# A change to a kernel

A Trainium2 kernel in raw Bass. Each change is traced through the code before it is run; then its result is given, and at the end why.

## The inputs

From the reference program:

~~~python
kernel_name = 'mk_xattn_ffn_d1_seqx_r8_ec91f8'
~~~

The reference program's inputs, by name, type and shape:

~~~text
x: float32 [8, 128, 512]
ctx_4096: float32 [8, 128, 512]
L0_xattn_Wq: float32 [512, 512]
L0_xattn_bq: float32 [512]
L0_xattn_Wk: float32 [512, 512]
L0_xattn_bk: float32 [512]
L0_xattn_Wv: float32 [512, 512]
L0_xattn_bv: float32 [512]
L0_xattn_interference: float32 [16, 4, 4]
L0_xattn_amp: float32 [1]
L0_xattn_Wo: float32 [512, 512]
L0_xattn_bo: float32 [512]
L0_ffn_W_gate: float32 [1376, 512]
L0_ffn_W_up: float32 [1376, 512]
L0_ffn_W_down: float32 [512, 1376]
~~~

## The kernel

This version passes the check below. Parts that the changes do not touch are left out, as marked.

~~~python
import concourse.bass as bass
from concourse import mybir
from contextlib import ExitStack
F32 = mybir.dt.float32
F32R = mybir.dt.float32r
ACT = mybir.ActivationFunctionType
ALU = mybir.AluOpType
AX = mybir.AxisListType
P = 128
B, S, D = 8, 128, 512
H, M, DK = 16, 4, 8
KB = D // P
GH = H // KB
F = 1376
FB = -(-F // P)
EPS = 1e-5
PARTS = 3
ROWS = M * PARTS * DK
PER = 3
REG = -(-H // PER)
LAG_B = 12
LAG_V = LAG_B + 2
HALF = H // 2
KST = 3
PTN = 3
# ... lines 26 to 56 stand in the diff
        for c in range(2):
            place(t + region_last((RC, REG)[c] - 1) + LAG_V + 2, "norm_out", b, c)
        place(t + 33, "oT", b)
        place(t + 35, "out", b)
        place(t + 37, "norm2", b)
# ... lines 62 to 73 stand in the diff
    ACTED = {j: n + 1 for n, j in enumerate(j for j in every if j[0] in ON_ACT or j[:2] == ("proj", VW))}
    DONE = {j: n + 1 for n, j in enumerate(
        j for j in order if j[0] not in ("shift", "biasT", "norm_out") and j[:2] != ("proj", VW))}
    with ExitStack() as ctx:
        sem = lambda n: ctx.enter_context(nc.semaphore(n))
        scr = nc.dram_tensor("stack_scratch", [2, 2, M, PARTS, DK, H, S], F32, kind="Internal").ap()
        x2d = nc.dram_tensor("x2_scratch", [2, P, KB, B * S], F32, kind="Internal").ap()
        x1d = nc.dram_tensor("x1_scratch", [B, S, D], F32, kind="Internal").ap()
        PS = ctx.enter_context(nc.psum_tensor("PS", [P, 8, 512], F32))
        def alloc(stack):
            return lambda n, s, d=F32: stack.enter_context(nc.sbuf_tensor(n, s, d))
        sb = alloc(ctx)
        ident = sb("ident", [P, P])
        neghalf = sb("neghalf", [P, 1])
        one = ExitStack()
        sb = alloc(one)
# ... lines 90 to 115 stand in the diff
        mask64 = sb("mask64", [64, M])
        sel = sb("sel", [64, HALF, P], F32R)
        Vpad = [sb(f"Vpad{i}", [P, H, M, 32]) for i in range(2)]
        xin = sb("xin", [P, D])
        xres = sb("xres", [P, D])
        cin = sb("cin", [P, KB, S])
# ... lines 122 to 127 left out
        xTH = sb("xTH", [P, KB, S], F32R)
        xTL = sb("xTL", [P, KB, S], F32R)
        kq = sb("kq", [P, D])
        kqH = [sb(f"kqH{w}", [P, M, S], F32R) for w in range(2)]
        kqL = [sb(f"kqL{w}", [P, M, S], F32R) for w in range(2)]
# ... lines 133 to 138 stand in the diff
        on = sb("on", [P, D])
        oTH = sb("oTH", [P, KB, S], F32R)
        oTL = sb("oTL", [P, KB, S], F32R)
# ... lines 142 to 147 left out
        sb = alloc(two)
        fin = [[sb(f"fin{i}{k}", [P, D]) for k in range(3)] for i in range(2)]
        gH, gL, uH, uL, dH, dL = fw = [[] for _ in range(6)]
        def block_of_weights(j):
            for k, name in enumerate(("gH", "gL", "uH", "uL", "dH", "dL")):
                fw[k].append(sb(f"{name}{j}", [P, D], F32R))
# ... lines 154 to 168 stand in the diff
        x_in, c_in, xres_in = sem("x_in"), sem("c_in"), sem("xres_in")
# ... lines 170 to 183 stand in the diff
        ffw_high, ffw_low = sem("ffw_high"), sem("ffw_low")
# ... lines 185 to 191 stand in the diff
        def ended(eng, *j):
            if j[0] == "norm_out":
                eng.wait_ge(on_ready, 3 * j[1] + 1 + 2 * j[2])
            elif j in DONE:
                eng.wait_ge(dve_done, DONE[j])
            else:
# ... lines 198 to 212 stand in the diff
                since(sp, ffw_low, 3 * (j - 1))
                for t, W in enumerate((WgT, WuT)):
                    sp.dma_start(fin[j % 2][t][:, 0:KB * mj].rearrange("p (k f) -> p k f", k=KB),
                                 W[:, j * P:j * P + mj].rearrange("(k p) f -> p k f", p=P)).then_inc(ffw_in[j % 2], 16)
                sp.dma_start(fin[j % 2][2][0:mj, :], WdT[j * P:j * P + mj, :]).then_inc(ffw_in[j % 2], 16)
            def load_x2(half):
                for p in range(2):
                    sp.dma_start(x2[half][p][:, :, :].bitcast(F32), x2d[p, :, :, half * TOK:half * TOK + TOK]
                                 ).then_inc(x2_in[half], 16)
# ... lines 222 to 232 stand in the diff
                    if j[0] == "stack":
                        w = j[1]
                        ended(sp, *j)
                        own = scr[w, b % 2]
                        for part, src in enumerate(((kqH, kqL, kqH), (kqH, kqH, kqL))[w]):
                            sp.dma_start(own[:, part].rearrange("m d h t -> (d h) m t"),
# ... lines 239 to 246 stand in the diff
                        sp.dma_start((Kst, Qst)[w][b % ring][:, :, :].rearrange("p h t -> p (h t)").bitcast(F32),
                                     own.rearrange("m s d h t -> (m s d) (h t)")).then_inc(stack_in[w][b % ring], 16)
                    if j[0] == "oT":
                        since(sp, x2n_ready, b)
                        since(sp, x1_written, 16 * b)
                        sp.dma_start(xres[:, :], x[b]).then_inc(xres_in, 16)
                    if j[0] == "out":
                        ended(sp, *j)
                        sp.dma_start(x1d[b], xres[:, :]).then_inc(x1_written, 16)
# ... lines 256 to 260 left out
                    if j[0] == "ffw":
                        if b == 0:
                            ended(sp, "proj", VW, B - 1)
                        load_weights(b)
                    if j[0] == "x2_load":
# ... lines 266 to 288 stand in the diff
            pool.memset(neghalf[:, :], -0.5).then_inc(pool_setup, 1)
            pool.wait_ge(pool_setup, 2)
            pool.affine_select(out=ident[:, :], in_=ident[:, :], compare_op=ALU.not_equal, fill=1.0, base=0,
                               pattern=[[-1, P]], channel_multiplier=1).then_inc(pool_setup, 1)
            for v in Vpad:
                pool.memset(v[:, :, :, :], 0.0).then_inc(pool_setup, 1)
            pool.wait_ge(pool_setup, 5)
            for v in Vpad:
                for i in range(PER):
                    pool.memset(v[:, i:H:PER, :, DK * PER + i], 1.0).then_inc(pool_setup, 1)
            def spread(w, q):
                b, u = q // KB, q % KB
                ring = (KST, 2)[w]
# ... lines 302 to 307 stand in the diff
            def power(b):
                pool.wait_ge(stat, 3 * b + 3)
                pool.tensor_tensor(rstd[:, :], ve[:, :], neghalf[:, :], ALU.pow).then_inc(rstd_ready, 1)
# ... lines 311 to 317 stand in the diff
                b, u = divmod(q, KB)
                if u == 0 and 0 < b + 1 < B:
                    power(b + 1)
                if u == 1 and 0 <= b - 2 < B:
                    power2(b - 2)
                if 0 <= q - 2 < KB * B:
                    spread(QW, q - 2)
                if q + 1 < KB * B:
                    spread(KW, q + 1)
        @block.scalar
        def _(act):
            def high(dst, src):
                act.activation(dst, src, ACT.Copy).then_inc(act_done, 1)
# ... lines 331 to 337 stand in the diff
                act.wait_ge(ffw_in[j % 2], 48 * (j // 2 + 1))
# ... lines 339 to 349 stand in the diff
                        high(WH[w][:, k, :].rearrange("p (m d h) -> p m d h", m=M, d=DK),
                             ps.rearrange("p (h d m) -> p m d h", h=H, d=DK))
                    if j[0] == "Wo":
                        act.wait_ge(w_in[3], 16)
                        high(WH[3][:, :, :], Wn[3][:, :, :])
                    if j[0] == "biasT":
                        multiplied(act, *j)
                        high(bvT[:, :, :], ps.rearrange("p (k t) -> p k t", k=KB))
                    if j[0] == "split_ctx":
                        act.wait_ge(c_in, 16 * (b + 1))
# ... lines 360 to 370 left out
                    if j[:2] == ("proj", VW):
                        multiplied(act, *j)
                        act.wait_ge(pool_setup, 11)
                        since(act, v_ready, H * (b - 1))
                        for i in range(PER):
                            last = act.activation(Vpad[b % 2][:, i:H:PER, :, DK * i:DK * i + DK],
                                                  ps.rearrange("p (m d h) -> p h m d", m=M, d=DK)[:, i:H:PER],
                                                  ACT.Copy)
                        last.then_inc(act_done, 1)
                    if j[0] == "shift":
                        _, b, half = j
# ... lines 382 to 384 left out
                        for m in range(M):
                            last = act.activation(nmbd[k % 2][:, m, :], ps[0:64, 0:S], ACT.Copy,
                                                  scale=mask64[:, m:m + 1])
                        last.then_inc(act_done, 1)
                    if j[0] == "oT":
                        multiplied(act, *j)
                        since(act, x2_written, 32 * b)
                        high(oTH[:, :, :], ps.rearrange("p (k t) -> p k t", k=KB))
                    if j[0] == "x2T":
                        multiplied(act, *j)
                        high(oTH[:, :, :], ps.rearrange("p (k t) -> p k t", k=KB))
# ... lines 396 to 401 stand in the diff
                    act.wait_ge(b_ready, e + 1)
                    since(act, v_ready, e - PTN + 1)
                    act.activation(PT[e % PTN][:, :, :], PS[:, 2 + e % 2, :].rearrange("p (m t) -> p m t", m=M),
                                   ACT.Exp, scale=DK ** -0.5).then_inc(exp_ready, 1)
                b, h = divmod(g - LAG_V - 1, H)
                if 0 <= b < B and h in [region_last(r) for r in range(REG)]:
                    r = h // PER
                    act.wait_ge(v_ready, H * b + h + 1)
# ... lines 410 to 444 stand in the diff
                                  blk[:, :].unsqueeze(2).broadcast_to([P, P // M, M]), ALU.mult).then_inc(mixed, 1)
# ... lines 446 to 456 stand in the diff
            def split_weights_low(j):
                mj = min(P, F - j * P)
                for t, (lo, hi, rows, cols) in enumerate(
                        ((gL, gH, P, KB * mj), (uL, uH, P, KB * mj), (dL, dH, mj, D))):
                    dve.wait_ge(ffw_high, 3 * j + t + 1)
                    dve.tensor_tensor(lo[j][0:rows, 0:cols], fin[j % 2][t][0:rows, 0:cols],
                                      hi[j][0:rows, 0:cols].bitcast(F32), ALU.subtract).then_inc(ffw_low, 1)
            def moments(rows, arrived, count, st, m, v, done, b):
                dve.wait_ge(arrived, count)
                dve.bn_stats(st[:, :], rows[:, :]).then_inc(done, 1)
                dve.wait_ge(done, 3 * b + 1)
# ... lines 468 to 473 stand in the diff
                    b, h = divmod(g, H)
                    dve.wait_ge(a_ready, g + 1)
                    dve.tensor_reduce(mx[:, :, h], PS[:, g % 2, :].rearrange("p (m t) -> p m t", m=M),
                                      AX.X, ALU.max, negate=True).then_inc(max_ready, 1)
                for j in at.get(g, []):
# ... lines 479 to 484 stand in the diff
                            ps.rearrange("p (h d m) -> p m d h", h=H, d=DK),
                            WH[w][:, k, :].rearrange("p (m d h) -> p m d h", m=M, d=DK)).then_inc(dve_done, 1)
                    if j[0] == "bias" and j[1] != VW:
                        multiplied(dve, *j)
                        dve.tensor_copy(bias[j[1]][:, :].rearrange("p (m d h) -> p m d h", m=M, d=DK),
                                        ps.rearrange("p (h d m) -> p m d h", h=H, d=DK)).then_inc(dve_done, 1)
                    if j == ("bias", VW):
                        multiplied(dve, *j)
                        for r in range(REG):
                            k = min(PER, H - PER * r)
                            c0 = r * PER * M * DK
                            last = dve.tensor_copy(
                                bvo[:, c0:c0 + k * M * DK].rearrange("p (m i d) -> p m i d", m=M, i=k),
                                ps[:, c0:c0 + k * M * DK].rearrange("p (i d m) -> p m i d", m=M, i=k))
                        last.then_inc(dve_done, 1)
                    if j[0] == "bias_out":
                        multiplied(dve, *j)
# ... lines 502 to 508 stand in the diff
                        moments(xin, x_in, 16 * (b + 1), stats, mv, ve, stat, b)
                    if j[:2] == ("proj", KW):
                        dve.wait_ge(rstd_ready, b + 1)
                        dve.tensor_scalar(xin[:, :], xin[:, :], mv[:, 0:1], rstd[:, 0:1],
                                          ALU.subtract, ALU.mult).then_inc(xn_ready, 1)
                    if j[0] == "proj" and j[1] != VW:
                        multiplied(dve, *j)
                        dve.tensor_tensor(kq[:, :], ps, bias[j[1]][:, :], ALU.add).then_inc(dve_done, 1)
                    if j[0] == "xT":
                        low(j, xTL[:, :, :], ps.rearrange("p (k t) -> p k t", k=KB), xTH[:, :, :]
                            ).then_inc(dve_done, 1)
                    if j[0] == "stack":
                        w = j[1]
                        low(j, kqL[w][:, :, :], ps.rearrange("p (m t) -> p m t", m=M), kqH[w][:, :, :]
                            ).then_inc(dve_done, 1)
                    if j[0] == "norm_out":
                        _, b, c = j
                        multiplied(dve, *j)
                        for r0, nr, k in (((0, RC, PER),), ((RC, REG - RC - 1, PER), (REG - 1, 1, H - PER * (REG - 1)))
# ... lines 528 to 536 left out
                            dve.tensor_tensor(
                                on[:, c0:c0 + nr * k * M * DK].rearrange("p (s i d) -> p s i d", s=nr * M, i=k),
                                cols[:, :, 0:DK * k].rearrange("p s (i d) -> p s i d", i=k),
                                sums.unsqueeze(3).broadcast_to([P, nr * M, k, DK]), ALU.mult).then_inc(on_ready, 1)
# ... lines 541 to 543 left out
                    if j[0] == "out":
                        dve.wait_ge(xres_in, 16 * (b + 1))
                        dve.tensor_tensor(xres[:, :], xres[:, :], bob[:, :], ALU.add).then_inc(resid, 1)
                        dve.wait_ge(resid, b + 1)
                        multiplied(dve, *j)
                        dve.tensor_tensor(xres[:, :], ps, xres[:, :], ALU.add).then_inc(dve_done, 1)
                        moments(xres, dve_done, DONE[j], stats2, mv2, ve2, stat2, b)
                    if j[0] == "norm2":
# ... lines 552 to 554 left out
                        dve.tensor_scalar(on[:, :], xres[:, :], mv2[:, 0:1], rstd2[:, 0:1],
                                          ALU.subtract, ALU.mult).then_inc(x2n_ready, 1)
# ... lines 557 to 562 left out
                if 0 <= b < B and h in (HALF - 1, H - 1):
                    k = 2 * b + h // HALF
                    mine = mx[:, :, h + 1 - HALF:h + 1]
                    dve.wait_ge(max_ready, g + 1)
                    if k:
                        multiplied(dve, "shift", (k - 1) // 2, (k - 1) % 2)
                    dve.tensor_copy(nm[:, :, 0, :], mine).then_inc(nm_ready, 1)
# ... lines 570 to 604 stand in the diff
                k = 0
                for i in range(n):
                    for l, r in ((0, 0), (0, 1), (1, 0)):
# ... lines 608 to 613 stand in the diff
                    if h == 0:
                        pe.wait_ge(stack_in[QW][b % 2], 16 * (b // 2 + 1))
                    if h % GH == 0:
                        pe.wait_ge(bd_built[KW], M * (g // GH + 1))
                    since(pe, max_ready, g - 1)
                    pe.matmul(PS[:, g % 2, :], Qst[b % 2][:, h, :],
                              Kbd[g // GH % 2][:, h % GH].rearrange("p m t -> p (m t)"),
# ... lines 621 to 626 stand in the diff
                    ps = PS[:, 6 + n % 2, :]
                    if n >= 2:
                        ended(pe, *order[n - 2])
                    if j[0] == "W":
                        _, w, k = j
                        pe.wait_ge(w_in[w], 16)
                        pe.wait_ge(mixed, 1 + 2 * KB)
                        for f in range(KB):
                            last = pe.matmul(ps[:, f * P:f * P + P], Wn[w][:, f, k * P:k * P + P], BD[:, f, :],
                                             start=True, stop=True)
                    if j[0] == "bias":
                        pe.wait_ge(wide, 1)
                        for f in range(KB):
                            last = pe.matmul(ps[:, f * P:f * P + P], bwide[:, j[1], f, :], BD[:, f, :],
                                             start=True, stop=True)
                    if j[0] == "biasT":
                        ended(pe, "bias", VW)
                        for k in range(KB):
                            last = pe.transpose(ps[:, k * S:k * S + S], bvo[:, k * P:k * P + P], ident[:, :])
                    if j[0] == "bias_out":
                        ended(pe, "biasT")
                        pe.wait_ge(w_in[3], 16)
                        for k in range(KB):
                            last = pe.matmul(ps, bvT[:, k, :], Wn[3][:, k, :], start=(k == 0), stop=(k == KB - 1))
                    if j[0] == "proj":
                        w = j[1]
                        if w == QW:
                            ended(pe, "xT", b)
                            X = (xTH, xTL)
                        else:
                            pe.wait_ge(low_ctx, b + 1)
                            X = (cH, cL)
                        last = product(ps, lambda p, i: X[p][:, i, :], lambda p, i: (WH, WL)[p][w][:, i, :], KB)
                    if j[0] == "xT":
                        pe.wait_ge(xn_ready, b + 1)
                        for k in range(KB):
                            last = pe.transpose(ps[:, k * S:k * S + S], xin[:, k * P:k * P + P], ident[:, :])
                    if j[0] == "stack":
                        w = j[1]
                        ended(pe, "proj", w, b)
                        for k in range(KB):
                            last = pe.transpose(ps[:, k * S:k * S + S], kq[:, k * P:k * P + P], ident[:, :])
                    if j[0] == "shift":
                        pe.wait_ge(nm_ready, 2 * (2 * j[1] + j[2]) + 2)
                        last = pe.transpose(ps[0:64, 0:S], nm[:, :, :, :].rearrange("p m s h -> p (m s h)").bitcast(F32),
                                            ident[:, :])
                    if j[0] == "norm_out":
                        _, b, c = j
                        pe.wait_ge(reg_ready, REG * b + (RC, REG)[c])
                        for r in range(*((0, RC), (RC, REG))[c]):
                            last = pe.transpose(ps[:, (r - RC * c) * P:(r - RC * c + 1) * P], reg[r][:, :], ident[:, :])
                    if j[0] == "oT":
                        pe.wait_ge(on_ready, 3 * (b + 1))
                        for k in range(KB):
                            last = pe.transpose(ps[:, k * S:k * S + S], on[:, k * P:k * P + P], ident[:, :])
                    if j[0] == "x2T":
                        pe.wait_ge(x2n_ready, b + 1)
                        for k in range(KB):
# ... lines 685 to 691 stand in the diff
                e = g - LAG_B
                if 0 <= e < B * H:
                    b, h = divmod(e, H)
                    if h == 0:
                        pe.wait_ge(stack_in[KW][b % KST], 16 * (b // KST + 1))
                    if h % GH == 0:
                        pe.wait_ge(bd_built[QW], M * (e // GH + 1))
                    if h % HALF == 0:
                        ended(pe, "shift", b, h // HALF)
                        pe.wait_ge(dve_setup, 5)
# ... lines 702 to 704 left out
                    pe.matmul(PS[:, 2 + e % 2, :], sel[:, h % HALF, :],
                              nmbd[e // HALF % 2][:, :, :].rearrange("p m t -> p (m t)"),
                              start=False, stop=True).then_inc(b_ready, 1)
                v = g - LAG_V
                if 0 <= v < B * H:
# ... lines 710 to 716 left out
                    pe.wait_ge(exp_ready, v + 1)
                    for m in range(M):
                        last = pe.matmul(PS[32 * m:32 * m + 32, 4 + rg % 2, 0:S], Vpad[b % 2][:, h, m, :],
                                         PT[v % PTN][:, m, :], start=(i == 0), stop=(h == region_last(r)),
                                         tile_position=(0, 32 * m))
                    last.then_inc(v_ready, 1)
            def down(n):
# ... lines 724 to 757 stand in the diff
    import concourse.bacc as _bacc
    from concourse import mybir as _mybir
# ... lines 760 to 787 left out
~~~

## The check

Each version is built for the chip and then run in the instruction-level simulator with its race detector on. The run must end, and the outputs must be finite and agree with the reference within bounds. A version can fail by a data race, a semaphore race, a deadlock, NaN or inf, wrong values, a read of memory that it has not written, or a refusal by the build. The simulator fills memory that was never written with NaN and refuses most reads of bytes that still belong to an earlier tile.

## Change 1, to the kernel above

~~~diff
--- before.py
+++ after.py
@@ -26,31 +26,31 @@
 TOK = 512
 KW, QW, VW = range(3)
 RC = 4
-FIRST = -17
+FIRST = -4
 EARLY = 3
+LEAD = 2
 def region_last(r):
     return min(PER * r + PER, H) - 1
 def plan():
     at = {}
     def place(step, *job):
         at.setdefault(max(step, FIRST), []).append(job)
-    for w in (KW, QW, VW):
-        for k in range(KB):
-            place(FIRST, "W", w, k)
-        place(FIRST, "bias", w)
-    place(FIRST, "Wo")
-    place(-10, "biasT")
-    place(-9, "bias_out")
+    W = lambda w: [("W", w, k) for k in range(KB)]
+    for job in (*W(KW), ("norm", 0), ("split_ctx", 0), ("bias", KW), ("proj", KW, 0), *W(QW), ("stack", KW, 0),
+                ("xT", 0), ("bias", QW), ("proj", QW, 0), *W(VW)[:2], ("stack", QW, 0), *W(VW)[2:],
+                ("proj", VW, 0), ("bias", VW), ("Wo",), ("biasT",), ("bias_out",)):
+        place(FIRST, *job)
     for b in range(B):
         t = H * (b - 1)
-        place(t - 3, "norm", b)
-        place(t, "split_ctx", b)
-        place(t + 1, "proj", KW, b)
-        place(t + 3, "xT", b)
-        place(t + 4, "stack", KW, b)
-        place(t + 6, "proj", QW, b)
-        place(t + 8, "stack", QW, b)
-        place(t + 15, "proj", VW, b)
+        if b:
+            place(t - 3, "norm", b)
+            place(t, "split_ctx", b)
+            place(t + 1, "proj", KW, b)
+            place(t + 3, "xT", b)
+            place(t + 4, "stack", KW, b)
+            place(t + 6, "proj", QW, b)
+            place(t + 8, "stack", QW, b)
+            place(t + 15, "proj", VW, b)
         t += H
         place(t + HALF + 1, "shift", b, 0)
         place(t + H + 1, "shift", b, 1)
@@ -62,12 +62,18 @@
         place(t + 38, "x2T", b)
     for j in range(EARLY):
         place(H * (B - 1) + 2 + 4 * j, "ffw", j)
-    place(H * B + LAG_B, "x2_load", 0)
+    t = H * B
+    place(t + 1, "x2_load", 0)
+    place(t + 14, "gate", 0)
+    place(t + 16, "up", 0)
+    place(t + 18, "gate", 1)
+    place(t + 20, "up", 1)
+    place(t + 23, "ffw", EARLY)
     return range(FIRST, max(at) + 1), at
 def build(nc, x, ctxT, Wq, Wk, Wv, WoT, bq, bk, bv, bo, mix, amp, WgT, WuT, WdT, out):
     steps, at = plan()
-    NO_PRODUCT = ("split_ctx", "norm", "norm2", "Wo", "ffw", "x2_load")
-    order = [j for g in steps for j in at.get(g, []) if j[0] not in NO_PRODUCT]
+    NO_BANK = ("split_ctx", "norm", "norm2", "Wo", "ffw", "x2_load", "gate", "up")
+    order = [j for g in steps for j in at.get(g, []) if j[0] not in NO_BANK]
     JOB = {j: n for n, j in enumerate(order)}
     ON_ACT = ("W", "Wo", "xT", "stack", "oT", "x2T", "split_ctx", "shift", "biasT")
     every = [j for g in steps for j in at.get(g, [])]
@@ -90,26 +96,26 @@
         WH, WL = [None] * 4, [None] * 4
         for w in range(3):
             WH[w], WL[w] = sb(f"WH{w}", [P, KB, D], F32R), sb(f"WL{w}", [P, KB, D], F32R)
+        Kbd = [sb(f"Kbd{i}", [ROWS, GH, M, S], F32R) for i in range(2)]
+        Kst = [sb("Kst0", [ROWS, H, S], F32R)]
+        Qst = [sb("Qst0", [ROWS, H, S], F32R)]
         prep = ExitStack()
         sbp = alloc(prep)
         Wn = [None] * 4
-        for w in (3, 0, 1, 2):
+        for w in (2, 3, 0, 1):
             Wn[w] = sbp(f"Wn{w}", [P, KB, D])
-        mixs = sbp("mixs", [P, KB, M])
-        amps = sbp("amps", [P, 1])
         BD = sbp("BD", [P, KB, P])
-        bcol = sbp("bcol", [P, 3, KB])
         bwide = sbp("bwide", [P, 3, KB, P])
-        blk = sbp("blk", [P, P // M])
-        selc = sbp("selc", [64, HALF])
-        bvo = sbp("bvo", [P, D])
-        bvT = sbp("bvT", [P, KB, P])
         prep.close()
-        Kbd = [sb(f"Kbd{i}", [ROWS, GH, M, S], F32R) for i in range(2)]
         Qbd = [sb(f"Qbd{i}", [ROWS, GH, M, S], F32R) for i in range(2)]
-        Kst = [sb(f"Kst{i}", [ROWS, H, S], F32R) for i in range(KST)]
-        Qst = [sb(f"Qst{i}", [ROWS, H, S], F32R) for i in range(2)]
+        Kst += [sb(f"Kst{i}", [ROWS, H, S], F32R) for i in range(1, KST)]
+        Qst += [sb("Qst1", [ROWS, H, S], F32R)]
         WH[3], WL[3] = sb("WH3", [P, KB, D], F32R), sb("WL3", [P, KB, D], F32R)
+        mixs = sb("mixs", [P, KB, M])
+        amps = sb("amps", [P, 1])
+        bcol = sb("bcol", [P, 3, KB])
+        blk = sb("blk", [P, P // M])
+        selc = sb("selc", [64, HALF])
         bias = [sb(f"bias{w}", [P, D]) for w in range(2)]
         bob = sb("bob", [P, D])
         mask96 = sb("mask96", [ROWS, M])
@@ -133,6 +139,11 @@
         mx = sb("mx", [P, M, H])
         nm = sb("nm", [P, M, 2, HALF], F32R)
         nmbd = [sb(f"nmbd{i}", [64, M, S], F32R) for i in range(2)]
+        prep = ExitStack()
+        sbp = alloc(prep)
+        bvo = sbp("bvo", [P, D])
+        bvT = sbp("bvT", [P, KB, P])
+        prep.close()
         PT = [sb(f"PT{i}", [P, M, S]) for i in range(PTN)]
         reg = [sb(f"reg{i}", [P, S]) for i in range(REG)]
         rec = sb("rec", [P, RC * M, PER])
@@ -154,15 +165,15 @@
         for j in range(EARLY):
             block_of_weights(j)
         x2 = [[sb(f"x2{p}{i}", [P, KB, TOK], F32R) for p in "HL"] for i in range(2)]
-        for j in range(EARLY, FB):
-            block_of_weights(j)
-        x1in = [sb(f"x1in{i}", [P, D]) for i in range(2)]
         th = sb("th", [P, TOK])
         hu = sb("hu", [P, TOK])
         hf = sb("hf", [P, TOK])
         hH = [sb(f"hH{i}", [P, TOK], F32R) for i in range(2)]
         hL = [sb(f"hL{i}", [P, TOK], F32R) for i in range(2)]
-        yo = [sb(f"yo{i}", [P, D]) for i in range(2)]
+        for j in range(EARLY, FB):
+            block_of_weights(j)
+        x1in = [sb(f"x1in{i}", [P, D]) for i in range(4)]
+        yo = [sb(f"yo{i}", [P, D]) for i in range(4)]
         two.close()
         mix_in, bias_in, bo_in = [sem(n) for n in ("mix_in", "bias_in", "bo_in")]
         w_in = [sem(f"w_in{w}") for w in range(4)]
@@ -170,14 +181,15 @@
         stack_written = [sem(f"stack_written{w}") for w in range(2)]
         stack_in = [[sem(f"stack_in{w}{i}") for i in range((KST, 2)[w])] for w in range(2)]
         x1_written = sem("x1_written")
-        pool_setup, dve_setup, mixed, wide = sem("pool_setup"), sem("dve_setup"), sem("mixed"), sem("wide")
+        pool_setup, dve_setup, mixed, wide, wo_low = [
+            sem(n) for n in ("pool_setup", "dve_setup", "mixed", "wide", "wo_low")]
         job_ready, dve_done, act_done = sem("job_ready"), sem("dve_done"), sem("act_done")
         low_ctx, stat, rstd_ready, xn_ready = sem("low_ctx"), sem("stat"), sem("rstd_ready"), sem("xn_ready")
         nm_ready, rec_ready, on_ready, resid = sem("nm_ready"), sem("rec_ready"), sem("on_ready"), sem("resid")
         a_ready, max_ready, b_ready, exp_ready, v_ready, reg_ready = [
             sem(n) for n in ("a_ready", "max_ready", "b_ready", "exp_ready", "v_ready", "reg_ready")]
         bd_built = [sem("kbd_built"), sem("qbd_built")]
-        x1_in = [sem(f"x1_in{i}") for i in range(2)]
+        x1_in = [sem(f"x1_in{i}") for i in range(4)]
         stat2, rstd2_ready, x2n_ready = [sem(n) for n in ("stat2", "rstd2_ready", "x2n_ready")]
         x2_written, x2_in = sem("x2_written"), [sem(f"x2_in{i}") for i in range(2)]
         ffw_in = [sem(f"ffw_in{i}") for i in range(2)]
@@ -185,7 +197,7 @@
         g_ready, u_ready, th_ready, hu_ready, hf_ready, hH_ready, hL_ready, y_ready = [
             sem(n) for n in ("g_ready", "u_ready", "th_ready", "hu_ready", "hf_ready", "hH_ready", "hL_ready", "y_ready")]
         y_added = sem("y_added")
-        out_written = [sem(f"out_written{i}") for i in range(2)]
+        out_written = [sem(f"out_written{i}") for i in range(4)]
         def since(eng, s, n):
             if n > 0:
                 eng.wait_ge(s, n)
@@ -198,15 +210,22 @@
                 eng.wait_ge(act_done, ACTED[j])
         def multiplied(eng, *j):
             eng.wait_ge(job_ready, JOB[j] + 1)
+        def downs(n):
+            return n + 1 + 3 * ((n + 1) // FB)
         block = ctx.enter_context(nc.Block())
         @block.sync
         def _(sp):
             sp.dma_start(mixs[:, :, :], mix.rearrange("(g p) j -> p g j", p=P)).then_inc(mix_in, 16)
             sp.dma_start(amps[:, :], amp).then_inc(mix_in, 16)
-            for w, (W, bb) in enumerate(((Wk, bk), (Wq, bq), (Wv, bv))):
-                sp.dma_start(Wn[w][:, :, :], W.rearrange("(g p) c -> p g c", p=P)).then_inc(w_in[w], 16)
+            columns = lambda v: v.rearrange("(k p) c -> p k c", p=P)
+            sp.dma_start(Wn[KW][:, :, :], columns(Wk)).then_inc(w_in[KW], 16)
+            sp.dma_start(xin[:, :], x[0]).then_inc(x_in, 16)
+            sp.dma_start(cin[:, :, :], columns(ctxT[0])).then_inc(c_in, 16)
+            for w, bb in enumerate((bk, bq, bv)):
                 sp.dma_start(bcol[:, w, :], bb).then_inc(bias_in, 16)
-            sp.dma_start(Wn[3][:, :, :], WoT.rearrange("(k p) n -> p k n", p=P)).then_inc(w_in[3], 16)
+            sp.dma_start(Wn[QW][:, :, :], columns(Wq)).then_inc(w_in[QW], 16)
+            sp.dma_start(Wn[VW][:, :, :], columns(Wv)).then_inc(w_in[VW], 16)
+            sp.dma_start(Wn[3][:, :, :], columns(WoT)).then_inc(w_in[3], 16)
             sp.dma_start(bob[:, :], bo).then_inc(bo_in, 16)
             def load_weights(j):
                 mj = min(P, F - j * P)
@@ -222,11 +241,9 @@
             for g in steps:
                 for j in at.get(g, []):
                     b = j[-1]
-                    if j[0] == "split_ctx":
-                        since(sp, low_ctx, b)
+                    if j[0] == "split_ctx" and b:
+                        sp.wait_ge(low_ctx, b)
                         sp.dma_start(cin[:, :, :], ctxT[b].rearrange("(k p) t -> p k t", p=P)).then_inc(c_in, 16)
-                    if j[0] == "norm" and b == 0:
-                        sp.dma_start(xin[:, :], x[b]).then_inc(x_in, 16)
                     if j[0] == "xT" and b + 1 < B:
                         multiplied(sp, *j)
                         sp.dma_start(xin[:, :], x[b + 1]).then_inc(x_in, 16)
@@ -239,8 +256,9 @@
                                          src[w][:, :, :].bitcast(F32)).then_inc(stack_written[w], 16)
                         sp.wait_ge(stack_written[w], 16 * PARTS * (b + 1))
                         ring = (KST, 2)[w]
-                        if b == 0:
+                        if b == 1:
                             ended(sp, "bias_out")
+                            sp.wait_ge(wo_low, 1)
                         if b >= ring:
                             sp.wait_ge((b_ready, a_ready)[w], H * (b - ring + 1))
                             sp.wait_ge(bd_built[w], M * KB * (b - ring + 1))
@@ -266,23 +284,24 @@
                         sp.wait_ge(a_ready, B * H)
                         sp.wait_ge(x2_written, 32 * 4)
                         load_x2(0)
+            load_weights(EARLY + 1)
             sp.wait_ge(x2_written, 32 * B)
             sp.wait_ge(b_ready, B * H)
             load_x2(1)
+            for j in range(EARLY + 2, FB):
+                load_weights(j)
             sp.wait_ge(x1_written, 16 * B)
-            for j in range(EARLY, FB):
-                load_weights(j)
-            for b in range(B):
-                if b >= 2:
-                    sp.wait_ge(y_added, b - 1)
-                sp.dma_start(x1in[b % 2][:, :], x1d[b]).then_inc(x1_in[b % 2], 16)
-                if b >= 1:
-                    sp.wait_ge(y_added, b)
-                    sp.dma_start(out[b - 1], yo[(b - 1) % 2][:, :]).then_inc(out_written[(b - 1) % 2], 16)
-            sp.wait_ge(y_added, B)
-            sp.dma_start(out[B - 1], yo[(B - 1) % 2][:, :]).then_inc(out_written[(B - 1) % 2], 16)
+            for b in range(4):
+                sp.dma_start(x1in[b][:, :], x1d[b]).then_inc(x1_in[b], 16)
+            for b in range(4):
+                sp.wait_ge(y_added, b + 1)
+                sp.dma_start(out[b], yo[b][:, :]).then_inc(out_written[b], 16)
+                sp.dma_start(x1in[b][:, :], x1d[b + 4]).then_inc(x1_in[b], 16)
+            for b in range(4, B):
+                sp.wait_ge(y_added, b + 1)
+                sp.dma_start(out[b], yo[b - 4][:, :]).then_inc(out_written[b - 4], 16)
             for written in out_written:
-                sp.wait_ge(written, 16 * (B // 2))
+                sp.wait_ge(written, 32)
         @block.gpsimd
         def _(pool):
             pool.memset(ident[:, :], 0.0).then_inc(pool_setup, 1)
@@ -302,6 +321,11 @@
                 pool.wait_ge(stack_in[w][b % ring], 16 * (b // ring + 1))
                 since(pool, (a_ready, b_ready)[w], GH * (q - 1))
                 st, bd = ((Kst, Kbd), (Qst, Qbd))[w]
+                if (w, q) == (QW, 0):
+                    ended(pool, "bias_out")
+                    pool.wait_ge(wo_low, 1)
+                if (w, q) == (KW, 0):
+                    pool.wait_ge(dve_setup, 2)
                 for m in range(M):
                     pool.tensor_scalar(bd[q % 2][:, :, m, :], st[b % ring][:, GH * u:GH * u + GH, :].bitcast(F32),
                                        mask96[:, m:m + 1], 1.0, ALU.mult, ALU.mult).then_inc(bd_built[w], 1)
@@ -311,7 +335,6 @@
             def power2(b):
                 pool.wait_ge(stat2, 3 * b + 3)
                 pool.tensor_tensor(rstd2[:, :], ve2[:, :], neghalf[:, :], ALU.pow).then_inc(rstd2_ready, 1)
-            pool.wait_ge(dve_setup, 1)
             power(0)
             spread(KW, 0)
             for q in range(KB * (B + 2) + 2):
@@ -331,7 +354,8 @@
             def split_h_high(n):
                 mj = min(P, F - (n % FB) * P)
                 act.wait_ge(hf_ready, n + 1)
-                since(act, y_ready, n - 1)
+                if n >= 2:
+                    act.wait_ge(y_ready, downs(n - 2))
                 act.activation(hH[n % 2][0:mj, :], hf[0:mj, :], ACT.Copy).then_inc(hH_ready, 1)
             def split_weights_high(j):
                 mj = min(P, F - j * P)
@@ -339,11 +363,24 @@
                 for t, W in enumerate((gH, uH)):
                     act.activation(W[j][:, 0:KB * mj], fin[j % 2][t][:, 0:KB * mj], ACT.Copy).then_inc(ffw_high, 1)
                 act.activation(dH[j][0:mj, :], fin[j % 2][2][0:mj, :], ACT.Copy).then_inc(ffw_high, 1)
+            def half_tanh(n):
+                mj = min(P, F - (n % FB) * P)
+                act.wait_ge(g_ready, n + 1)
+                since(act, hu_ready, n)
+                act.activation(th[0:mj, :], PS[0:mj, n % 2, :], ACT.Tanh, scale=0.5).then_inc(th_ready, 1)
+            act.wait_ge(bias_in, 48)
+            act.activation(bwide[:, :, :, :].rearrange("p w g t -> p (w g) t"),
+                           bcol[:, :, :].rearrange("p w g -> p (w g)").unsqueeze(2).broadcast_to([P, 3 * KB, P]),
+                           ACT.Copy).then_inc(wide, 1)
             for g in steps:
                 for j in at.get(g, []):
                     b = j[-1]
                     n = JOB.get(j)
                     ps = None if n is None else PS[:, 6 + n % 2, :]
+                    if j[0] == "gate":
+                        half_tanh(j[1])
+                    if j[0] == "up":
+                        split_h_high(j[1])
                     if j[0] == "W":
                         _, w, k = j
                         multiplied(act, *j)
@@ -396,6 +433,8 @@
                     if j[0] == "ffw":
                         if b == 0:
                             ended(act, "proj", VW, B - 1)
+                        if b == EARLY:
+                            act.wait_ge(b_ready, B * H)
                         split_weights_high(b)
                 e = g - LAG_B
                 if 0 <= e < B * H:
@@ -410,35 +449,24 @@
                     if b:
                         multiplied(act, "norm_out", b - 1, int(r >= RC))
                     act.activation(reg[r][:, :], PS[:, 4 + (REG * b + r) % 2, 0:S], ACT.Copy).then_inc(reg_ready, 1)
-            for n in range(2 * FB):
-                j = n % FB
-                mj = min(P, F - j * P)
-                if n == 0:
+            for n in range(LEAD, 2 * FB):
+                if n == LEAD:
                     ended(act, "x2T", B - 1)
-                    split_weights_high(EARLY)
-                if n + EARLY + 1 < FB:
-                    split_weights_high(n + EARLY + 1)
-                if n >= 1:
-                    split_h_high(n - 1)
-                act.wait_ge(g_ready, n + 1)
-                since(act, hu_ready, n)
-                act.activation(th[0:mj, :], PS[0:mj, 4 + n % 2, :], ACT.Tanh, scale=0.5).then_inc(th_ready, 1)
-            split_h_high(2 * FB - 1)
+                half_tanh(n)
+                split_h_high(n)
+                if EARLY < n + 2 < FB:
+                    split_weights_high(n + 2)
         @block.vector
         def _(dve):
             dve.wait_ge(pool_setup, 3)
+            dve.tensor_reduce(blk[:, :], ident[:, :].rearrange("p (k j) -> p k j", j=M),
+                              AX.X, ALU.add).then_inc(dve_setup, 1)
             dve.tensor_reduce(mask96[:, :], ident[0:ROWS, 0:ROWS].rearrange("p (m j) -> p m j", m=M),
-                              AX.X, ALU.add).then_inc(dve_setup, 1)
-            dve.tensor_reduce(mask64[:, :], ident[0:64, 0:64].rearrange("p (m j) -> p m j", m=M),
-                              AX.X, ALU.add).then_inc(dve_setup, 1)
-            dve.tensor_reduce(selc[:, :], ident[0:64, 0:64].rearrange("p (j h) -> p h j", h=HALF),
-                              AX.X, ALU.add).then_inc(dve_setup, 1)
-            dve.tensor_reduce(blk[:, :], ident[:, :].rearrange("p (k j) -> p k j", j=M),
                               AX.X, ALU.add).then_inc(dve_setup, 1)
             dve.wait_ge(mix_in, 32)
             dve.tensor_scalar(mixs[:, :, :], mixs[:, :, :], amps[:, 0:1], 0.1, ALU.mult, ALU.mult).then_inc(mixed, 1)
             dve.wait_ge(mixed, 1)
-            dve.wait_ge(dve_setup, 4)
+            dve.wait_ge(dve_setup, 1)
             for g in range(KB):
                 dve.tensor_tensor(BD[:, g, :].rearrange("p (k j) -> p k j", j=M),
                                   mixs[:, g, :].unsqueeze(1).broadcast_to([P, P // M, M]),
@@ -446,11 +474,14 @@
             dve.wait_ge(mixed, 1 + KB)
             for g in range(KB):
                 dve.tensor_tensor(BD[:, g, :], BD[:, g, :], ident[:, :], ALU.add).then_inc(mixed, 1)
-            dve.tensor_copy(sel[:, :, :], selc[:, :].unsqueeze(2).broadcast_to([64, HALF, P])).then_inc(dve_setup, 1)
-            dve.wait_ge(bias_in, 48)
-            dve.tensor_copy(bwide[:, :, :, :].rearrange("p w g t -> p (w g) t"),
-                            bcol[:, :, :].rearrange("p w g -> p (w g)").unsqueeze(2).broadcast_to([P, 3 * KB, P])
-                            ).then_inc(wide, 1)
+            def shift_masks():
+                dve.tensor_reduce(mask64[:, :], ident[0:64, 0:64].rearrange("p (m j) -> p m j", m=M),
+                                  AX.X, ALU.add).then_inc(dve_setup, 1)
+                dve.tensor_reduce(selc[:, :], ident[0:64, 0:64].rearrange("p (j h) -> p h j", h=HALF),
+                                  AX.X, ALU.add).then_inc(dve_setup, 1)
+                dve.wait_ge(dve_setup, 4)
+                dve.tensor_copy(sel[:, :, :], selc[:, :].unsqueeze(2).broadcast_to([64, HALF, P])
+                                ).then_inc(dve_setup, 1)
             def low(j, dst, src, hi):
                 dve.wait_ge(act_done, ACTED[j])
                 return dve.tensor_tensor(dst, src, hi.bitcast(F32), ALU.subtract)
@@ -468,6 +499,20 @@
                 dve.bn_aggr(m[:, :], st[:, :]).then_inc(done, 1)
                 dve.wait_ge(done, 3 * b + 2)
                 dve.tensor_scalar(v[:, :], m[:, 1:2], EPS, None, ALU.add).then_inc(done, 1)
+            def gated(n):
+                mj = min(P, F - (n % FB) * P)
+                dve.wait_ge(th_ready, n + 1)
+                since(dve, hf_ready, n)
+                dve.scalar_tensor_tensor(out=hu[0:mj, :], in0=th[0:mj, :], scalar=1.0, in1=PS[0:mj, n % 2, :],
+                                         op0=ALU.add, op1=ALU.mult).then_inc(hu_ready, 1)
+                dve.wait_ge(hu_ready, n + 1)
+                dve.wait_ge(u_ready, n + 1)
+                since(dve, hL_ready, n)
+                dve.scalar_tensor_tensor(out=hf[0:mj, :], in0=hu[0:mj, :], scalar=0.5, in1=PS[0:mj, 2 + n % 2, :],
+                                         op0=ALU.mult, op1=ALU.mult).then_inc(hf_ready, 1)
+                dve.wait_ge(hH_ready, n + 1)
+                dve.tensor_tensor(hL[n % 2][0:mj, :], hf[0:mj, :], hH[n % 2][0:mj, :].bitcast(F32), ALU.subtract
+                                  ).then_inc(hL_ready, 1)
             rec_used = [0]
             for g in steps:
                 if 0 <= g < B * H:
@@ -479,6 +524,8 @@
                     b = j[-1]
                     n = JOB.get(j)
                     ps = None if n is None else PS[:, 6 + n % 2, :]
+                    if j[0] == "up":
+                        gated(j[1])
                     if j[0] == "W":
                         _, w, k = j
                         low(j, WL[w][:, k, :].rearrange("p (m d h) -> p m d h", m=M, d=DK),
@@ -502,7 +549,8 @@
                         dve.wait_ge(bo_in, 16)
                         dve.tensor_tensor(bob[:, :], ps, bob[:, :], ALU.add).then_inc(dve_done, 1)
                     if j[0] == "Wo":
-                        low(j, WL[3][:, :, :], Wn[3][:, :, :], WH[3][:, :, :]).then_inc(wide, 1)
+                        low(j, WL[3][:, :, :], Wn[3][:, :, :], WH[3][:, :, :]).then_inc(wo_low, 1)
+                        shift_masks()
                     if j[0] == "split_ctx":
                         low(j, cL[:, :, :], cin[:, :, :], cH[:, :, :]).then_inc(low_ctx, 1)
                     if j[0] == "norm":
@@ -570,35 +618,18 @@
                     dve.wait_ge(nm_ready, 2 * k + 1)
                     dve.tensor_tensor(nm[:, :, 1, :], mine, nm[:, :, 0, :].bitcast(F32), ALU.subtract
                                       ).then_inc(nm_ready, 1)
-            for n in range(2 * FB):
-                j = n % FB
-                mj = min(P, F - j * P)
-                if n == 0:
-                    split_weights_low(EARLY)
-                if n + EARLY + 1 < FB:
-                    split_weights_low(n + EARLY + 1)
-                dve.wait_ge(th_ready, n + 1)
-                since(dve, hf_ready, n)
-                dve.scalar_tensor_tensor(out=hu[0:mj, :], in0=th[0:mj, :], scalar=1.0, in1=PS[0:mj, 4 + n % 2, :],
-                                         op0=ALU.add, op1=ALU.mult).then_inc(hu_ready, 1)
-                dve.wait_ge(hu_ready, n + 1)
-                dve.wait_ge(u_ready, n + 1)
-                since(dve, hL_ready, n)
-                dve.scalar_tensor_tensor(out=hf[0:mj, :], in0=hu[0:mj, :], scalar=0.5, in1=PS[0:mj, 6 + n % 2, :],
-                                         op0=ALU.mult, op1=ALU.mult).then_inc(hf_ready, 1)
-                dve.wait_ge(hH_ready, n + 1)
-                dve.tensor_tensor(hL[n % 2][0:mj, :], hf[0:mj, :], hH[n % 2][0:mj, :].bitcast(F32), ALU.subtract
-                                  ).then_inc(hL_ready, 1)
-                if n == FB or n == 2 * FB - 1:
-                    half = 0 if n == FB else 1
-                    dve.wait_ge(y_ready, FB * (half + 1))
+            for n in range(LEAD, 2 * FB):
+                gated(n)
+                if EARLY < n + 2 < FB:
+                    split_weights_low(n + 2)
+                if n in (FB, 2 * FB - 1):
+                    half = int(n > FB)
                     for t in range(4):
-                        b = 4 * half + t
-                        dve.wait_ge(x1_in[b % 2], 16 * (b // 2 + 1))
-                        if b >= 2:
-                            dve.wait_ge(out_written[b % 2], 16 * (b // 2))
-                        dve.tensor_tensor(yo[b % 2][:, :], PS[:, t, :], x1in[b % 2][:, :], ALU.add
-                                          ).then_inc(y_added, 1)
+                        dve.wait_ge(y_ready, downs(FB * (half + 1) - 2) + t + 1)
+                        dve.wait_ge(x1_in[t], 16 * (half + 1))
+                        if half:
+                            dve.wait_ge(out_written[t], 16)
+                        dve.tensor_tensor(yo[t][:, :], PS[:, 4 + t, :], x1in[t][:, :], ALU.add).then_inc(y_added, 1)
         @block.tensor
         def _(pe):
             def product(out_, lhs, rhs, n):
@@ -608,6 +639,22 @@
                         last = pe.matmul(out_, lhs(l, i), rhs(r, i), start=(k == 0), stop=(k == 3 * n - 1))
                         k += 1
                 return last
+            def gate_or_up(n, up):
+                half, j = divmod(n, FB)
+                mj = min(P, F - j * P)
+                if n >= 2:
+                    pe.wait_ge((hu_ready, hf_ready)[up], n - 1)
+                elif up:
+                    pe.wait_ge(exp_ready, B * H)
+                else:
+                    pe.wait_ge(max_ready, B * H)
+                if not up:
+                    if j == 0:
+                        pe.wait_ge(x2_in[half], 32)
+                    pe.wait_ge(ffw_low, 3 * (j + 1))
+                W = ((gH, gL), (uH, uL))[up]
+                product(PS[0:mj, 2 * up + n % 2, :], lambda p, i: W[p][j][:, i * mj:i * mj + mj],
+                        lambda p, i: x2[half][p][:, i, :], KB).then_inc((g_ready, u_ready)[up], 1)
             for g in steps:
                 if 0 <= g < B * H:
                     b, h = divmod(g, H)
@@ -621,6 +668,8 @@
                               start=True, stop=True).then_inc(a_ready, 1)
                 for j in at.get(g, []):
                     b = j[-1]
+                    if j[0] in ("gate", "up"):
+                        gate_or_up(j[1], int(j[0] == "up"))
                     n = JOB.get(j)
                     if n is None:
                         continue
@@ -685,7 +734,7 @@
                             last = pe.transpose(ps[:, k * S:k * S + S], on[:, k * P:k * P + P], ident[:, :])
                     if j[0] == "out":
                         ended(pe, "oT", b)
-                        pe.wait_ge(wide, 2)
+                        pe.wait_ge(wo_low, 1)
                         last = product(ps, lambda p, i: (oTH, oTL)[p][:, i, :],
                                        lambda p, i: (WH, WL)[p][3][:, i, :], KB)
                     last.then_inc(job_ready, 1)
@@ -724,34 +773,23 @@
                 half, j = divmod(n, FB)
                 mj = min(P, F - j * P)
                 pe.wait_ge(hL_ready, n + 1)
-                if j == 0:
-                    if half:
-                        pe.wait_ge(y_added, 4)
-                    else:
-                        pe.wait_ge(exp_ready, B * H)
-                        pe.wait_ge(max_ready, B * H)
                 for t in range(4):
+                    if j == 0 and half:
+                        pe.wait_ge(y_added, t + 1)
                     for k, (a, c) in enumerate(((hH, dH), (hH, dL), (hL, dH))):
-                        last = pe.matmul(PS[:, t, :], a[n % 2][0:mj, t * S:t * S + S], c[j][0:mj, :],
+                        last = pe.matmul(PS[:, 4 + t, :], a[n % 2][0:mj, t * S:t * S + S], c[j][0:mj, :],
                                          start=(j == 0 and k == 0), stop=(j == FB - 1 and k == 2))
-                last.then_inc(y_ready, 1)
+                    if j == FB - 1 or t == 3:
+                        last.then_inc(y_ready, 1)
             pe.wait_ge(reg_ready, REG * B)
-            for n in range(2 * FB):
-                half, j = divmod(n, FB)
-                mj = min(P, F - j * P)
-                if n == 0:
-                    ended(pe, *order[-2])
-                    ended(pe, *order[-1])
-                if j == 0:
-                    pe.wait_ge(x2_in[half], 32)
-                pe.wait_ge(ffw_low, 3 * (j + 1))
-                since(pe, hf_ready, n - 1)
-                for W, bank, s in (((gH, gL), 4, g_ready), ((uH, uL), 6, u_ready)):
-                    product(PS[0:mj, bank + n % 2, :], lambda p, i: W[p][j][:, i * mj:i * mj + mj],
-                            lambda p, i: x2[half][p][:, i, :], KB).then_inc(s, 1)
-                if n >= 1:
-                    down(n - 1)
-            down(2 * FB - 1)
+            ended(pe, *order[-2])
+            ended(pe, *order[-1])
+            for n in range(LEAD, 2 * FB):
+                down(n - LEAD)
+                for up in range(2):
+                    gate_or_up(n, up)
+            for n in range(2 * FB - LEAD, 2 * FB):
+                down(n)
 _OUTS = [((B, S, D), "float32")]
 def kernel(**inputs):
     import numpy as _np
~~~

### Trace

1. Hunks in order.
- Plan: FIRST goes from -17 to -4, with an explicit first-step job list. It adds jobs gate 0/1, up 0/1 and ffw 3, and moves x2_load to step 129.
- SBUF, phase one: Kbd, Kst0 and Qst0 move before `prep`. Wn, BD and bwide are overlaid by Qbd, Kst1/2 and Qst1. mixs, amps, bcol, blk and selc now last for all of phase one. bvo and bvT lie under PT0 and PT1.
- SBUF, phase two: th to hL move before weight blocks 3..10. x1in and yo have four slots each.
- Semaphores: `wo_low` is new; `x1_in` and `out_written` have four each.
- SP: early loads are reordered, the release wait moves to b == 1, and the `x1_written` wait moves after the weight loads.
- Pool: waits move into `spread`.
- Act: bwide fill, half_tanh, a new tail loop.
- DVE: masks reordered, `gated`, a new tail.
- PE: gate_or_up on banks 0-3, down on banks 4-7, y_ready counted per t in the last block.

2. Does the prep overlay release in time? Wn2 and Wn3 sit at 0-16 KiB of prep, Wn0 and Wn1 at 16-32, BD and bwide at 32-40. Over them come Qbd (16 KiB), Kst1 and Kst2 (16) and Qst1 (8). Pool waits `ended(pool, "bias_out")` and `wo_low` before Qbd. SP waits for the same two before the b = 1 stacks. The PE reads of Wn, BD and bwide precede bias_out on an in-order engine, and the reads of Wn3 by Act and DVE precede wo_low. Closed by those two waits.

3. bvo and bvT under PT0 and PT1: Act writes PT after `act.wait_ge(b_ready, e + 1)`. That increment comes from a PE matmul at step 12, behind biasT and bias_out on PE. Closed.

4. First-step job numbers: W KW are 0-3, bias KW 4, proj KW 5, W QW 6-9, stack KW 10, xT 11, bias QW 12, proj QW 13. PE waits `ended(pe, *order[n - 2])`. For proj KW that is job 3, so every W KW is split. For proj QW it is job 11. Weight reads are covered. Pool's power(0) needs stat 3 from norm 0, and neghalf is Pool's own, with `pool_setup` 2 waited. No cycle appears here.

5. What about the bias rows in that new order? DVE runs bias QW, `dve.tensor_copy(bias[j[1]]...).then_inc(dve_done, 1)`, and its very next instruction is proj QW: `multiplied(dve, *j)`, then `dve.tensor_tensor(kq[:, :], ps, bias[j[1]][:, :], ALU.add)`. The second reads what the first writes. The only wait between is job_ready >= 14. PE's proj QW (job 13) waited for job 11, DONE of xT, which DVE finished before bias QW. The first PE wait covering job 12 is at job 14, W VW 0, after proj QW. So job_ready 14 does not imply that the bias copy has completed.

6. Does program order on DVE cover it? The Trainium skill's VectorE page says the DRAIN does not make a same-engine read-after-write safe, and that a reader with no semaphore can see stale bytes. The kernel respects this elsewhere: `dve.wait_ge(hu_ready, n + 1)` and `dve.wait_ge(resid, b + 1)` both guard DVE against DVE.
For KW the shape is the same: bias KW is job 4 and proj KW job 5 waits for job 3. There a `tensor_scalar` on xin stands between, but no semaphore carries the copy's completion. In the old plan every bias job stood at step -17 before biasT and bias_out, and the n-2 waits of later jobs carried the completion of bias KW and bias QW to the first proj. The new order removes that chain. This is an unordered pair on bias[0] and bias[1], met in the first step.

7. Phase-two overlay. Bases: fin 0-12 KiB, blocks 0-2 12-48, x2[0] 48-64, x2[1] 64-80, th to hL 80-94, block 3 94-106, and 12 KiB per block after that. Phase one: WH/WL 0-48, Kbd 48-64, Kst0 and Qst0 64-80, Qbd 80-96, Kst1/2 96-112, Qst1 112-120, WH3/WL3 120-136.
x2[0] waits a_ready 128 and x2[1] waits b_ready 128. th follows g_ready from a PE at step 142, past the last Qbd read at step 139. Block 3 waits `act.wait_ge(b_ready, B * H)`, and block 4 onward waits for x2T 7. These close.

8. What of xres? After WL3 come about 320 B of small tiles, 6 KiB of bias and bob, masks, sel 4 KiB, Vpad 16 KiB and xin 2 KiB, so xres is near 168320-170368. Block 8 begins at 154 KiB, so dL8 is 167936-169984 and gH9 starts at 169984. Both cover xres, if the left-out lines 142-147 add nothing to the second stack.
A late reader of xres is the DMA `x1d[b]` for b = 7. The wait `sp.wait_ge(x1_written, 16 * B)` formerly preceded the late weight loads; now it follows them. DVE's split_weights_low(8) needs only ffw_in and ffw_high. The Trainium skill's DMA page says completion is not FIFO per issuing engine. Whether this overlap is an unordered pair is left open here; it would be met much later.

9. PSUM: gate n = 0,1 waits max_ready 128 for banks 0/1, and up waits exp_ready 128 for banks 2/3. For n >= 2 it waits hu_ready or hf_ready n-1, the readers of n-2. Banks 4-7 wait reg_ready 48 and the last two jobs. Closed.

10. Counts: downs(0) = 1, downs(9) = 10, downs(10) = 14, downs(20) = 24. down(10) raises y_ready to 11..14, and DVE at n = 11 waits 11 + t. down(21) raises it to 25..28, and DVE waits 24 + t + 1. PE's down(11) waits y_added t + 1. They agree.

11. Deadlock in the interleave: gate 0 at step 142, act tanh, norm_out 143 waiting on reg copies from act's step 142 (after its gate job), up 0 at 144, then gated and split_h_high. Each waits only for earlier steps or the same chain. No cycle found.

12. Space: phase two sums to 12 + 132 + 32 + 6 + 8 + 16 = 206 KiB = 210944 B, plus ident 512 and neghalf. That is under about 208 KiB by about 1.3 KiB. Phase one grows by about 300 B; its total has left-out lines.

13. Weighing: the bias read-after-write on DVE (steps 5 and 6) is present on every schedule and comes first. It is an unordered pair of accesses to SBUF, which the race detector should report before values are compared. The forecast is a data race.

Verdict before the run: it fails with a data race (chance of passing: 14 in 100).

### Result

The version failed with a data race.

~~~text
RaceCondition: Single-core race (core 0)
READ(bias0) without proper synchronization with prior op WRITE(bias0) which is DVE instruction #20, but this READ is only synchronized with DVE instructions through #19.
Prior Instruction I-1814 : DVE TensorCopy wait:S[job_ready]>=5 out=[dt.float32@bias0_set:[[512, 128], [1, 512]]] in=[dt.float32@PS_set+3072:[[4096, 128], [1, 4], [4, 8], [32, 16]]]  update:S[dve_done]++1
Current Instruction I-1818 : DVE TensorTensor wait:S[job_ready]>=6 out=[dt.float32@kq_set:[[512, 128], [1, 512]]] in=[dt.float32@PS_set+3584:[[4096, 128], [1, 512]], dt.float32@bias0_set:[[512, 128], [1, 512]]] op=AluOpType.add  update:S[dve_done]++1
~~~

## Trying a fix

Steps 5 and 6 found it: #20 is the copy into `bias0`, and `proj` KW waits only `job_ready` 6, reaching #19. A `dve_done` wait cures both biases. Likewise mended: `proj` VW (job 19), which waits job 17, never `W` VW 3 (job 18); the `x1_written` wait also goes back before the late loads.

~~~diff
--- before.py
+++ after.py
@@ -289,7 +289,7 @@
             sp.wait_ge(b_ready, B * H)
             load_x2(1)
+            sp.wait_ge(x1_written, 16 * B)
             for j in range(EARLY + 2, FB):
                 load_weights(j)
-            sp.wait_ge(x1_written, 16 * B)
             for b in range(4):
                 sp.dma_start(x1in[b][:, :], x1d[b]).then_inc(x1_in[b], 16)
@@ -562,4 +562,6 @@
                     if j[0] == "proj" and j[1] != VW:
                         multiplied(dve, *j)
+                        if b == 0:
+                            ended(dve, "bias", j[1])
                         dve.tensor_tensor(kq[:, :], ps, bias[j[1]][:, :], ALU.add).then_inc(dve_done, 1)
                     if j[0] == "xT":
@@ -700,4 +702,6 @@
                     if j[0] == "proj":
                         w = j[1]
+                        if b == 0:
+                            ended(pe, "W", w, KB - 1)
                         if w == QW:
                             ended(pe, "xT", b)
~~~

Each bias copy is now awaited through its own `dve_done` count before `kq` is formed, and PE awaits the last weight split of each projection. The moved `x1_written` wait precedes the loads that feed blocks 5 to 10, so `xres` is free by then. All three waits look back to work issued earlier, so no cycle or new count arises. The remaining risk is another hidden ordering fault, especially in left-out lines, or a space total; passing is likely. Chance of passing: 77 in 100.

The patched version passed the check.

The run confirms that nothing is reported any more; the patched version was not run on a chip. The patch cures the bias reads, and "waits only `job_ready` 6" omits `rstd_ready` >= 1. The PE and `x1_written` hunks were not tested alone. For KW and QW the PE wait is redundant. The moved wait keeps the loads of blocks 5 to 10 behind the x1 writes; its `xres` addresses rest partly on left-out lines.

## Why change 1 failed

The VectorE page decides it: program order on DVE does not make a read-after-write safe. Before the change every bias job stood earlier, and later `order[n - 2]` waits carried its completion.

On a chip the reported pair is unclear: the page says one intervening DVE op removes the staleness, and the xin `tensor_scalar` intervenes. For QW none does; PE's twelve matmuls may give the copy time, but no wait ensures it.

The trace in hindsight. Steps 5 and 6 decided it and named both bias buffers. Step 4 is false in "Weight reads are covered": this holds for KW and QW, but proj VW reads the block that W VW 3 splits and its waits do not cover that job. The patched version closes this second race, which no run reported. Step 8's xres overlap was not reported either and is not shown to be unordered; whether the addresses meet rests partly on left-out lines (142 to 147). The message names bias0 only; that the bias[1] pair is unordered too follows from the printed waits.

To carry over. When jobs are reordered under a "wait for the job two back" scheme, recompute for each consumer which producers its waits still cover, including a producer on the consumer's own Vector engine and the job directly before it.
